# A change to a kernel

A Trainium2 kernel in raw Bass. Each change is traced through the code before it is run; then its result is given, and at the end why.

## The inputs

The reference program's inputs, by name, type and shape:

~~~text
x: float32 [1, 128, 256, 256]
L0_conv_nonbatched_bias: float32 [1, 8, 256, 256]
L0_conv_Wq: float32 [256, 256]
L0_conv_Wk: float32 [256, 256]
L0_conv_Wv: float32 [256, 256]
L0_conv_Wg: float32 [256, 256]
L0_conv_gating_bias: float32 [256]
L0_conv_Wo: float32 [256, 256]
L0_conv_bo: float32 [256]
L1_conv_mask: float32 [1, 128, 256]
L1_conv_nonbatched_bias: float32 [1, 8, 256, 256]
L1_conv_w_qkv: float32 [768, 256]
L1_conv_w_gate: float32 [256, 256]
L1_conv_gating_bias: float32 [256]
L1_conv_w_o: float32 [256, 256]
L1_conv_b_o: float32 [256]
~~~

## The kernel

This version passes the check below. Parts that the changes do not touch are left out, as marked.

~~~python
import concourse.bass as bass
import concourse.mybir as mybir
from contextlib import ExitStack
ROWS, TOK, CH, HEADS, HC = 128, 256, 256, 8, 32
P = 128
CT = CH // P
TT = TOK // P
HG = HEADS // 4
# ... lines 9 to 14 stand in the diff
MASK_ROW = 96
# ... lines 16 to 22 stand in the diff
UNROLL = 4
FIRST_LOOP, LAST_LOOP = 8, 124
def place(h):
    return h % 4 * HG + h // 4
class Row:
    def __init__(self, layer, turns, off):
        self.layer, self.turns, self.off = layer, turns, off
    def plus(self, n):
        return Row(self.layer, self.turns, self.off + n)
    def active(self):
        return not isinstance(self.turns, int) or 0 <= self.off < ROWS
    def index(self):
        return self.turns * UNROLL + self.off
    def ring(self, n):
        return self.off % n
    def count(self, per_row, c):
        return self.turns * (UNROLL * per_row) + ((self.off + self.layer * ROWS) * per_row + c)
    def lap(self, n, per_lap, c):
        return self.turns * (UNROLL // n * per_lap) + ((self.off + self.layer * ROWS) // n * per_lap + c)
def slots(engine, layer, body):
    for s in range(-2, FIRST_LOOP):
        body(Row(layer, 0, s))
# ... lines 45 to 51 stand in the diff
        return
    engine.wait_ge(sem, value)
    if passed is not None and not isinstance(value, int):
        engine.sem_inc(passed, 1)
def build(nc, a, out):
    f32, f16 = mybir.dt.float32, mybir.dt.float16
    ALU, ACT = mybir.AluOpType, mybir.ActivationFunctionType
    x1 = nc.dram_tensor("layer0_out", (CH, ROWS * TOK), f32, kind="Internal").ap()
    mask_dram = nc.dram_tensor("mask_pieces", (ROWS, 2, TOK), f16, kind="Internal").ap()
    src = [a["xT"], x1]
    dst = [x1, out]
    ctx = ExitStack()
    with ctx:
        def sb(name, shape, dt):
            return ctx.enter_context(nc.sbuf_tensor(name, shape, dt))
        def sem(name):
            return ctx.enter_context(nc.semaphore(name))
        bias_q = sb("bias_q", [P, HEADS, TT, TOK], f32)
        bias_k = sb("bias_k", [P, HEADS, TT, TOK], f32)
        w_hi = [[sb(f"w_hi{l}{m}", [P, CT, CH], f16) for m in "qkvg"] for l in range(2)]
        w_lo = [[sb(f"w_lo{l}{m}", [P, CT, CH], f16) for m in "qkvg"] for l in range(2)]
        w_out_hi = [sb(f"w_out_hi{l}", [P, CT, CH], f16) for l in range(2)]
# ... lines 74 to 82 stand in the diff
        mask_pc = sb("mask_pc", [P, 2, TOK], f16)
        stats = sb("stats", [P, CT, ROWS, 6], f32)
        mean_var = sb("mean_var", [P, CT, 2], f32)
# ... lines 86 to 94 left out
        x_lo = sb("x_lo", [P, 2, CT, TOK], f16)
        qk_f32 = [sb(f"{m}_f32", [P, 2, HG, TOK], f32) for m in "qk"]
        qk_hi = [sb(f"{m}_hi", [P, 2, HG, TOK], f16) for m in "qk"]
# ... lines 98 to 114 stand in the diff
        attn = sb("attn", [P, 2, CT, TOK], f32)
        y = sb("y", [P, 2, CT, TOK], f32)
# ... lines 117 to 122 left out
            return ctx.enter_context(nc.psum_tensor(name, [P, 2, TOK], f32))
        max_bank = [bank(f"max_bank{i}") for i in range(2)]
# ... lines 125 to 131 stand in the diff
        w_out_in = sem("w_out_in")
        stack_init, mask_out = sem("stack_init"), sem("mask_out")
        stat_in = [sem(f"stat_in{i}") for i in range(2)]
        stat_used, w_hi_ready, w_lo_ready = sem("stat_used"), sem("w_hi_ready"), sem("w_lo_ready")
        zeroed, mask_fine_ready, gate_bias_ready = sem("zeroed"), sem("mask_fine_ready"), sem("gate_bias_ready")
        mask_step = sem("mask_step")
        norm_v, norm_c, norm_avg, norm_std = sem("norm_v"), sem("norm_c"), sem("norm_avg"), sem("norm_std")
        x_loaded = [sem(f"x_loaded{i}") for i in range(2)]
        x_norm_ready, x_hi_ready, x_lo_ready = sem("x_norm_ready"), sem("x_hi_ready"), sem("x_lo_ready")
        q_psum, k_psum, g_psum, v_psum = sem("q_psum"), sem("k_psum"), sem("g_psum"), sem("v_psum")
        qk_psum = [q_psum, k_psum]
        qk_hi_ready = [sem("q_hi_ready"), sem("k_hi_ready")]
        qk_f32_ready = [sem("q_f32_ready"), sem("k_f32_ready")]
# ... lines 145 to 171 stand in the diff
        @block.sync
        def _(sp):
            sp.dma_start(group_avg[:, :], a["group_avg"]).then_inc(const_in, 16)
            sp.dma_start(ident[:, :], a["ident"]).then_inc(const_in, 16)
            for i, n in enumerate(("L0_conv_gating_bias", "L1_conv_gating_bias")):
                sp.dma_start(gate_bias[:, i, :], a[n]).then_inc(const_in, 16)
            for i, n in enumerate(("L0_conv_bo", "L1_conv_b_o")):
                sp.dma_start(out_bias[:, i, :], a[n]).then_inc(const_in, 16)
# ... lines 180 to 184 left out
            for i in range(2):
                sp.dma_start(x_stat[i], channel_major(a["xT"], i * STAT_TOK, STAT_TOK)).then_inc(stat_in[i], 16)
            with sp.Fori(1, STAT_LOADS // 2) as c:
                for i in range(2):
                    wait(sp, stat_used, 2 * c + (i - 1), sp_passed)
                    sp.dma_start(x_stat[i], channel_major(a["xT"], c * (2 * STAT_TOK) + i * STAT_TOK, STAT_TOK)
                                 ).then_inc(stat_in[i], 16)
            sp.dma_start(mask_row[:, :], a["mask"]).then_inc(mask_in, 16)
            sp.dma_start(mask_bias[:, :, :], a["mask_k"]).then_inc(mask_in, 16)
            sp.wait_ge(zeroed, 4)
            for i in range(4):
                sp.dma_start(stack[1][MASK_ROW:MASK_ROW + 4, i], a["k_rows"]).then_inc(stack_init, 16)
            sp.wait_ge(mask_step, 3)
            sp.dma_start(mask_dram.rearrange("b r t -> b (r t)"), mask_pc[:, :, :].rearrange("p r t -> p (r t)")
                         ).then_inc(mask_out, 16)
            sp.wait_ge(mask_out, 16)
            sp.wait_ge(stack_init, 64)
            def load_bias_q(l):
                if l:
                    sp.wait_ge(max_done, 8 * ROWS)
                sp.dma_start(bias_q[:, :, :, :], a["bias_q"][l]).then_inc(bias_q_in, 16)
            def load_bias_k(l):
                if l:
                    sp.wait_ge(logits_ready, 8 * ROWS)
# ... lines 209 to 211 left out
            def slot(s):
                l = s.layer
                r = s.plus(2)
                if r.active():
# ... lines 216 to 228 stand in the diff
                    sp.dma_start(channel_major(dst[l], r.index() * TOK, TOK), y[:, i]).then_inc(y_out[i], 16)
                r = s
                if r.active():
                    i, b = r.ring(4), r.ring(2)
                    wait(sp, exp_psum, r.plus(-4).count(8, 8), sp_passed)
                    if l == 1:
                        sp.dma_start(stack[0][MASK_ROW:MASK_ROW + 2, i], a["q_rows"]).then_inc(stack_in[i], 16)
                        sp.dma_start(stack[1][MASK_ROW:MASK_ROW + 2, i],
                                     mask_dram[bass.ds(r.index(), 1)].rearrange("o r t -> (o r) t")
                                     .unsqueeze(1).broadcast_to([2, HEADS, TOK])).then_inc(stack_in[i], 16)
                    for m, part, ready, where in ((0, qk_hi, qk_hi_ready, (0, 1)), (1, qk_hi, qk_hi_ready, (0, 2)),
                                                  (0, qk_lo, qk_lo_ready, (2,)), (1, qk_lo, qk_lo_ready, (1,))):
# ... lines 241 to 253 stand in the diff
                        load_bias_k(0)
                    if l == 0 and s.off == ROWS + 1:
# ... lines 256 to 258 left out
                    if l == 1 and s.off == 1:
                        for i in range(2):
                            sp.wait_ge(y_out[i], 16 * (ROWS // 2))
                        sp.wait_ge(stats_ready, ROWS)
            for l in range(2):
                if l:
                    for i in range(2):
                        sp.wait_ge(y_out[i], 16 * (ROWS // 2 - 2))
                slots(sp, l, slot)
            for i in range(2):
                sp.wait_ge(y_out[i], 16 * ROWS)
        @block.gpsimd
        def _(pool):
            pool.memset(ones[:, :], 1.0).then_inc(zeroed, 1)
# ... lines 273 to 302 stand in the diff
                                       ).then_inc(gated_lo_ready, 1)
                r = s.plus(-3)
# ... lines 305 to 307 left out
                if r.active():
                    i = r.ring(2)
                    wait(pool, x_norm_ready, r.count(1, 1))
# ... lines 311 to 322 stand in the diff
                wait(pool, qk_hi_ready[m], r.count(1, 1), pool_passed)
                q = r.plus(-2)
                wait(pool, stack_in[q.ring(4)], stack_full(q), pool_passed)
                pool.tensor_tensor(qk_lo[m][:, b], qk_f32[m][:, b], qk_hi[m][:, b], ALU.subtract
                                   ).then_inc(qk_lo_ready[m], 1)
            def key_sum(r, g):
                wait(pool, probs_ready, r.count(4, 2 * g + 2), pool_passed)
                wait(pool, den_psum, r.plus(-1).count(2, g + 1), pool_passed)
                pr = probs[:, r.ring(2), 4 * g:4 * (g + 1)]
                pool.tensor_tensor(probs_sum[:, g], pr[:, :, 0, :], pr[:, :, 1, :], ALU.add).then_inc(sum_ready, 1)
# ... lines 333 to 335 left out
        def _(act):
# ... lines 337 to 342 left out
            for l in range(2):
                act.activation(w_out_hi[l][:, :, :], w_out_stage[:, l], ACT.Copy, scale=W_SCALE).then_inc(w_hi_ready, 1)
            def exponentials(r, g, tiles):
                l, i = r.layer, r.ring(2)
                if 0 in tiles:
                    wait(act, logits_ready, r.count(8, 4 * g + 4), act_passed)
                for t in tiles:
                    pr = probs[:, i, 4 * g:4 * (g + 1), t, :]
                    if l:
                        act.activation(pr, pr, ACT.Exp, bias=mask_bias[:, bass.ds(r.index(), 1), t]
                                       ).then_inc(probs_ready, 1)
                    else:
                        act.activation(pr, pr, ACT.Exp).then_inc(probs_ready, 1)
            def split(r, m):
                b = r.ring(2)
                ps = (pa, pb)[m]
                scale = (SCALING if m == 0 else 1.0) / W_SCALE
                act.wait_ge(qk_psum[m], r.count(1, 1))
                q = r.plus(-2)
                wait(act, stack_in[q.ring(4)], stack_full(q))
                wait(act, qk_lo_ready[m], r.plus(-2).count(1, 1))
                act.activation(qk_hi[m][:, b], ps[:, :, :], ACT.Copy, scale=scale).then_inc(qk_hi_ready[m], 1)
# ... lines 365 to 378 stand in the diff
                    if r.off == 0 and isinstance(r.turns, int):
                        act.wait_ge(norm_v, 6 * (l + 1))
                        act.wait_ge(w_lo_ready, 10)
                    wait(act, x_lo_ready, r.plus(-2).count(1, 1))
                    act.wait_ge(x_loaded[i], r.lap(2, 16, 16))
                    for c in range(CT):
# ... lines 385 to 401 stand in the diff
                    act.wait_ge(x_norm_ready, r.count(1, 1))
# ... lines 403 to 451 stand in the diff
            for l in range(2):
                for m in range(4):
# ... lines 454 to 472 left out
            for t in (mask_bias[:, :, :], mask_row[:, :]):
                op = dve.tensor_scalar(t, t, -1.0, 1e9, ALU.add, ALU.mult)
            op.then_inc(mask_step, 1)
# ... lines 476 to 486 stand in the diff
                    dve.wait_ge(stats_ready, ROWS)
                else:
# ... lines 489 to 493 left out
                dve.tensor_tensor(centred[:, :], pa[:, 0, 0:CT], mean_var[:, :, 0], ALU.subtract).then_inc(norm_v, 1)
                dve.tensor_scalar(neg_mean[:, :], pa[:, 0, 0:CT], -1.0, None, ALU.mult)
                dve.wait_ge(norm_v, 6 * l + 2)
                dve.tensor_tensor(centred[:, :], centred[:, :], centred[:, :], ALU.mult).then_inc(norm_v, 1)
                dve.wait_ge(norm_v, 6 * l + 3)
                dve.tensor_tensor(mean_var[:, :, 1], mean_var[:, :, 1], centred[:, :], ALU.add).then_inc(norm_c, 1)
                dve.wait_ge(norm_avg, 2 * l + 2)
                dve.tensor_scalar(spread[:, :], pb[:, 0, 0:CT], GN_EPS, None, ALU.add).then_inc(norm_v, 1)
                dve.wait_ge(norm_std, l + 1)
                dve.reciprocal(rstd[:, :], std[:, :]).then_inc(norm_v, 1)
                dve.wait_ge(norm_v, 6 * l + 5)
                dve.tensor_tensor(shift_x[:, :], neg_mean[:, :], rstd[:, :], ALU.mult).then_inc(norm_v, 1)
            def maxima(r, h):
                i = r.ring(2)
# ... lines 508 to 514 stand in the diff
                                                  in1=bias_q[:, h, t, :], scale=1.0 / FINE, scalar=-3.0e38,
                                                  op0=ALU.add, op1=ALU.max, accum_out=row_max[:, i, t, place(h):place(h) + 1])
                op.then_inc(max_done, 1)
            def logits(r, h):
                if h == 0 and isinstance(r.turns, int) and r.off == 0:
                    dve.wait_ge(bias_k_in, 16 * (r.layer + 1))
                dve.wait_ge(exp_psum, r.count(8, h + 1))
                if h % 4 == 0:
                    wait(dve, av_psum, r.plus(-2).count(2, h // 4 + 1))
# ... lines 524 to 585 stand in the diff
        @block.tensor
        def _(pe):
            pe.wait_ge(const_in, 96)
            pe.wait_ge(zeroed, 4)
            pe.wait_ge(w_lo_ready, 10)
            def project(r, m, ps, tile, last):
                l, b = r.layer, r.ring(2)
                terms = [(w, x, c) for w, x in ((w_hi, x_hi), (w_lo, x_hi), (w_hi, x_lo)) for c in range(CT)]
                cut = slice(tile * P, (tile + 1) * P)
                for n, (w, x, c) in enumerate(terms):
                    if m == 2:
                        lhs, rhs = x[:, b, c, cut], w[l][m][:, c, :]
                    else:
                        lhs, rhs = w[l][m][:, c, cut], x[:, b, c, :]
                    op = pe.matmul(ps[:, tile, :], lhs, rhs, start=(n == 0), stop=(n == len(terms) - 1))
                if last is not None:
                    op.then_inc(last, 1)
            def logits(r, h, of_max):
                i = r.ring(4)
                q, k = stack[0][:, i, place(h)], stack[1][:, i, place(h)]
                if of_max:
                    wait(pe, max_done, r.count(8, h - 1))
# ... lines 608 to 610 left out
                else:
                    wait(pe, logits_ready, r.count(8, h - 1))
                    n, bank_, done = EXP_K, exp_bank[h % 2], exp_psum
# ... lines 614 to 649 stand in the diff
                terms = [(w, g, e) for w, g in ((w_out_hi, gated_hi), (w_out_lo, gated_hi), (w_out_hi, gated_lo))
                         for e in range(CT)]
                for n, (w, g, e) in enumerate(terms):
                    op = pe.matmul(pa[:, o, :], w[l][:, e, o * P:(o + 1) * P], g[:, b, e, :],
                                   start=(n == 0), stop=(n == len(terms) - 1))
                if o == CT - 1:
# ... lines 656 to 661 stand in the diff
                            i = r.ring(4)
                            pe.wait_ge(stack_in[i], stack_full(r))
                        logits(r, step, True)
                    h = (step + EXP_LAG) % 8
# ... lines 666 to 687 stand in the diff
                        pe.wait_ge(x_hi_ready, s.count(1, 1))
# ... lines 689 to 730 stand in the diff
                pe.wait_ge(norm_c, l + 1)
                pe.matmul(pb[:, 0, 0:CT], group_avg[:, :], mean_var[:, :, 1], start=True, stop=True).then_inc(norm_avg, 1)
                slots(pe, l, slot)
def kernel(**inputs):
# ... lines 735 to 745 left out
    bias = np.stack([get("L0_conv_nonbatched_bias")[0], get("L1_conv_nonbatched_bias")[0]])
# ... lines 747 to 751 left out
    arrays = {
        "xT": x,
        "w_proj": np.stack([np.stack([by_channel(ws[0]), by_channel(ws[1]), ws[2].T, ws[3].T]) for ws in projections]),
        "w_out": np.stack([get("L0_conv_Wo").T, get("L1_conv_w_o").T]),
        "bias_q": bias.reshape(2, HEADS, TT, P, TOK).transpose(0, 3, 1, 2, 4),
        "bias_k": bias.reshape(2, HEADS, TOK, TT, P).transpose(0, 4, 1, 3, 2),
# ... lines 758 to 764 stand in the diff
    for name in ("L0_conv_gating_bias", "L1_conv_gating_bias", "L0_conv_bo", "L1_conv_b_o"):
        arrays[name] = get(name).reshape(CT, P).T
# ... lines 767 to 774 left out
~~~

## The check

Each version is built for the chip and then run in the instruction-level simulator with its race detector on. The run must end, and the outputs must be finite and agree with the reference within bounds. A version can fail by a data race, a semaphore race, a deadlock, NaN or inf, wrong values, a read of memory that it has not written, or a refusal by the build. The simulator fills memory that was never written with NaN and refuses most reads of bytes that still belong to an earlier tile.

## Change 1, to the kernel above

~~~diff
--- before.py
+++ after.py
@@ -9,6 +9,7 @@
 GROUP = 8
 W_SCALE = 256.0
 GATED_SCALE = 16.0
+V_SCALE = GATED_SCALE / 2
 SCALING = HC ** -0.5
 COARSE = 2.0 ** 15
 FINE = 8.0
@@ -16,7 +17,6 @@
 MAX_K = (96, 98)
 EXP_K = 100
 GN_EPS = 1e-5
-GATE_CAP = 1e15
 STAT_TOK = 2048
 STAT_LOADS = ROWS * TOK // STAT_TOK
 EXP_LAG = 4
@@ -45,7 +45,7 @@
     with engine.Fori(FIRST_LOOP // UNROLL, LAST_LOOP // UNROLL) as turns:
         for u in range(UNROLL):
             body(Row(layer, turns, u))
-    for s in range(LAST_LOOP, ROWS + 6):
+    for s in range(LAST_LOOP, ROWS + 5):
         body(Row(layer, 0, s))
 def wait(engine, sem, value, passed=None):
     if isinstance(value, int) and value <= 0:
@@ -74,9 +74,9 @@
         w_out_lo = [sb(f"w_out_lo{l}", [P, CT, CH], f16) for l in range(2)]
         out_bias = sb("out_bias", [P, 2, CT], f32)
         gate_bias = sb("gate_bias", [P, 2, CT], f32)
-        neg_gate_bias = sb("neg_gate_bias", [P, 2, CT], f32)
+        half_gate_bias = sb("half_gate_bias", [P, 2, CT], f32)
         group_avg = sb("group_avg", [P, P], f32)
-        ident = sb("ident", [P, P], f16)
+        ident = sb("ident", [P, P], f32)
         ones = sb("ones", [P, HC], f32)
         mask_bias = sb("mask_bias", [P, ROWS, TT], f32)
         mask_row = sb("mask_row", [P, TOK], f32)
@@ -98,17 +98,16 @@
         qk_lo = [sb(f"{m}_lo", [P, 2, HG, TOK], f16) for m in "qk"]
         stack = [sb(f"{m}_stack", [P, 4, HEADS, TOK], f16) for m in "qk"]
         v_sb = sb("v_sb", [P, 4, TT, CH], f32)
-        gate_exp = sb("gate_exp", [P, 4, HG, TOK], f32)
+        gate_tanh = sb("gate_tanh", [P, 4, HG, TOK], f32)
         row_max = sb("row_max", [P, 2, TT, HEADS], f32)
-        max_pc = sb("max_pc", [P, 2, TT, 4, HEADS], f16)
-        shift = sb("shift", [4 * HEADS, 2, TT, P], f16)
+        coarse = sb("coarse", [HEADS, 2, TOK], f16)
+        fine = sb("fine", [HEADS, 2, TOK], f16)
         probs = sb("probs", [P, 2, HEADS, TT, TOK], f32)
         probs_sum = sb("probs_sum", [P, HG, 4, TOK], f32)
-        denom = sb("denom", [P, 2, HG, TOK], f32)
-        log_den = sb("log_den", [P, HG, TOK], f32)
-        recip = sb("recip", [P, HG, TOK], f32)
-        newton = sb("newton", [P, HG, TOK], f32)
-        recip_neg = sb("recip_neg", [P, HG, TOK], f32)
+        avg = sb("avg", [P, HG, TOK], f32)
+        den_turned = sb("den_turned", [P, HG * TOK], f32)
+        recip_part = sb("recip_part", [P, HG * TOK // HC], f32)
+        recip = sb("recip", [P, HG * TOK], f32)
         gated = sb("gated", [P, 2, HG, TOK], f32)
         gated_hi = sb("gated_hi", [P, 2, HG, TOK], f16)
         gated_lo = sb("gated_lo", [P, 2, HG, TOK], f16)
@@ -125,7 +124,7 @@
         exp_bank = [bank(f"exp_bank{i}") for i in range(2)]
         pa, pb = bank("proj_a"), bank("proj_b")
         av_bank, den_bank = bank("av_bank"), bank("den_bank")
-        shift_ps = pb[:, :, :].rearrange("p a t -> p (a t)").bitcast(f16)
+        shift_ps = pb[0:HEADS, 0, :]
         sp_passed, pool_passed, act_passed, dve_passed = (sem(f"{e}_passed") for e in ("sp", "pool", "act", "dve"))
         const_in, w_in, mask_in = sem("const_in"), sem("w_in"), sem("mask_in")
         bias_q_in, bias_k_in = sem("bias_q_in"), sem("bias_k_in")
@@ -145,27 +144,32 @@
         qk_lo_ready = [sem("q_lo_ready"), sem("k_lo_ready")]
         stack_in = [sem(f"stack_in{i}") for i in range(4)]
         STACK_INC = [6 * 16, 8 * 16]
-        v_ready, gate_ready, gate_capped = sem("v_ready"), sem("gate_ready"), sem("gate_capped")
+        v_ready, gate_ready = sem("v_ready"), sem("gate_ready")
         max_psum, max_done = sem("max_psum"), sem("max_done")
         coarse_ready, fine_ready = sem("coarse_ready"), sem("fine_ready")
-        shift_psum, shift_ready = sem("shift_psum"), sem("shift_ready")
+        shift_psum = sem("shift_psum")
         shift_in = [sem(f"shift_in{i}") for i in range(4)]
+        SHIFT_INC = [2 * 16, 3 * 16]
         exp_psum, logits_ready = sem("exp_psum"), sem("logits_ready")
         probs_ready, sum_ready = sem("probs_ready"), sem("sum_ready")
         av_psum, den_psum = sem("av_psum"), sem("den_psum")
-        denom_ready, log_ready, recip_ready = sem("denom_ready"), sem("log_ready"), sem("recip_ready")
-        newton_ready, recip_neg_ready = sem("newton_ready"), sem("recip_neg_ready")
+        avg_ready, den_left = sem("avg_ready"), sem("den_left")
+        recip_part_ready, recip_ready = sem("recip_part_ready"), sem("recip_ready")
         gated_ready, out_psum = sem("gated_ready"), sem("out_psum")
         gated_hi_ready, gated_lo_ready = sem("gated_hi_ready"), sem("gated_lo_ready")
         res_in = [sem(f"res_in{i}") for i in range(2)]
         out_left = sem("out_left")
         y_ready, stats_ready = sem("y_ready"), sem("stats_ready")
         y_out = [sem(f"y_out{i}") for i in range(2)]
-        def stack_full(r):
-            inc = STACK_INC[r.layer]
+        def ring4_full(r, incs):
+            inc = incs[r.layer]
             if not r.active():
                 return 0
-            return r.turns * inc + (r.off // 4 * inc + r.layer * (ROWS // 4) * STACK_INC[0] + inc)
+            return r.turns * inc + (r.off // 4 * inc + r.layer * (ROWS // 4) * incs[0] + inc)
+        def stack_full(r):
+            return ring4_full(r, STACK_INC)
+        def shift_full(r):
+            return ring4_full(r, SHIFT_INC)
         def channel_major(x, first, n):
             return x.rearrange("(c p) t -> p c t", p=P)[:, :, bass.ds(first, n)]
         block = ctx.enter_context(nc.Block())
@@ -216,13 +220,25 @@
                     i = r.ring(2)
                     wait(sp, x_norm_ready, r.plus(-2).count(1, 1), sp_passed)
                     sp.dma_start(x_in[:, i], channel_major(src[l], r.index() * TOK, TOK)).then_inc(x_loaded[i], 16)
+                r = s.plus(-4)
+                if r.active():
+                    i = r.ring(2)
+                    wait(sp, y_out[i], r.plus(-2).lap(2, 16, 16), sp_passed)
+                    if l == 0:
+                        wait(sp, stats_ready, r.plus(-2).count(1, 1), sp_passed)
+                    sp.dma_start(y[:, i], channel_major(src[l], r.index() * TOK, TOK)).then_inc(res_in[i], 16)
                 r = s.plus(-2)
                 if r.active():
-                    i = r.ring(4)
-                    wait(sp, shift_ready, r.count(1, 1), sp_passed)
-                    sp.dma_start(stack[0][MASK_ROW:MASK_ROW + 4, i],
-                                 shift[:, r.ring(2)].rearrange("h t q -> h (t q)")).then_inc(shift_in[i], 16)
-                r = s.plus(-6)
+                    i, b = r.ring(4), r.ring(2)
+                    wait(sp, coarse_ready, r.count(1, 1), sp_passed)
+                    if l == 1:
+                        sp.dma_start(stack[0][MASK_ROW:MASK_ROW + 2, i], a["k_rows"][0:2]).then_inc(shift_in[i], 16)
+                    sp.dma_start(stack[0][MASK_ROW + 2:MASK_ROW + 3, i], coarse[:, b].unsqueeze(0)
+                                 ).then_inc(shift_in[i], 16)
+                    wait(sp, fine_ready, r.count(1, 1), sp_passed)
+                    sp.dma_start(stack[0][MASK_ROW + 3:MASK_ROW + 4, i], fine[:, b].unsqueeze(0)
+                                 ).then_inc(shift_in[i], 16)
+                r = s.plus(-5)
                 if r.active():
                     i = r.ring(2)
                     wait(sp, y_ready, r.count(1, 1), sp_passed)
@@ -241,13 +257,6 @@
                         wait(sp, ready[m], r.count(1, 1), sp_passed)
                         for w in where:
                             sp.dma_start(stack[m][HC * w:HC * (w + 1), i], part[m][:, b]).then_inc(stack_in[i], 16)
-                r = s.plus(-4)
-                if r.active():
-                    i = r.ring(2)
-                    wait(sp, y_out[i], r.plus(-2).lap(2, 16, 16), sp_passed)
-                    if l == 0:
-                        wait(sp, stats_ready, r.plus(-2).count(1, 1), sp_passed)
-                    sp.dma_start(y[:, i], channel_major(src[l], r.index() * TOK, TOK)).then_inc(res_in[i], 16)
                 if isinstance(s.turns, int):
                     if l == 0 and s.off == -1:
                         load_bias_q(0)
@@ -273,30 +282,29 @@
             for m in range(2):
                 pool.wait_ge(zeroed, m + 1)
                 pool.memset(stack[m][MASK_ROW:P, :, :, :], 0.0).then_inc(zeroed, 1)
-            pool.wait_ge(zeroed, 3)
-            pool.memset(max_pc[:, :, :, :, :], 0.0).then_inc(zeroed, 1)
             pool.wait_ge(const_in, 96)
-            pool.tensor_scalar(neg_gate_bias[:, :, :], gate_bias[:, :, :], -1.0, 1.0, ALU.mult, ALU.mult
+            pool.tensor_scalar(half_gate_bias[:, :, :], gate_bias[:, :, :], 0.5, 1.0, ALU.mult, ALU.mult
                                ).then_inc(gate_bias_ready, 1)
             def slot(s):
-                l = s.layer
+                r = s.plus(-5)
+                if r.active():
+                    i = r.ring(2)
+                    wait(pool, res_in[i], r.lap(2, 16, 16))
+                    wait(pool, out_left, r.count(1, 1), pool_passed)
+                    pool.tensor_tensor(y[:, i], y[:, i], attn[:, i], ALU.add).then_inc(y_ready, 1)
                 r = s.plus(-3)
                 if r.active():
                     key_sum(r, 0)
-                r = s.plus(-4)
-                if r.active():
-                    wait(pool, recip_neg_ready, r.plus(-1).count(1, 1))
-                    wait(pool, denom_ready, r.count(1, 1))
-                    wait(pool, recip_ready, r.count(1, 1), pool_passed)
-                    pool.tensor_tensor(newton[:, :, :], denom[:, r.ring(2)], recip[:, :, :], ALU.mult
-                                       ).then_inc(newton_ready, 1)
                 if s.active():
                     low_half(s, 0)
-                if s.active():
                     low_half(s, 1)
                 r = s.plus(-4)
                 if r.active():
                     b = r.ring(2)
+                    wait(pool, avg_ready, r.count(1, 1))
+                    wait(pool, recip_ready, r.count(1, 1), pool_passed)
+                    pool.tensor_tensor(gated[:, b].rearrange("p g t -> p (g t)"), avg[:, :, :].rearrange("p g t -> p (g t)"),
+                                       recip[:, :], ALU.mult).then_inc(gated_ready, 1)
                     wait(pool, out_psum, r.plus(-2).count(1, 1))
                     wait(pool, gated_hi_ready, r.count(1, 1), pool_passed)
                     pool.tensor_tensor(gated_lo[:, b], gated[:, b], gated_hi[:, b], ALU.subtract
@@ -311,12 +319,6 @@
                     wait(pool, g_psum, r.plus(-2).count(1, 1))
                     wait(pool, x_hi_ready, r.count(1, 1), pool_passed)
                     pool.tensor_tensor(x_lo[:, i], x_norm[:, i], x_hi[:, i], ALU.subtract).then_inc(x_lo_ready, 1)
-                r = s.plus(-5)
-                if r.active():
-                    i = r.ring(2)
-                    wait(pool, res_in[i], r.lap(2, 16, 16))
-                    wait(pool, out_left, r.count(1, 1), pool_passed)
-                    pool.tensor_tensor(y[:, i], y[:, i], attn[:, i], ALU.add).then_inc(y_ready, 1)
             def low_half(r, m):
                 b = r.ring(2)
                 wait(pool, qk_f32_ready[m], r.count(1, 1), pool_passed)
@@ -365,14 +367,25 @@
                 act.activation(qk_f32[m][:, b], ps[:, :, :], ACT.Copy, scale=scale).then_inc(qk_f32_ready[m], 1)
             def slot(s):
                 l = s.layer
+                r = s.plus(-5)
+                if r.active():
+                    i = r.ring(2)
+                    act.wait_ge(out_psum, r.count(1, 1))
+                    wait(act, y_ready, r.plus(-2).count(1, 1))
+                    for c in range(CT):
+                        op = act.activation(attn[:, i, c], pa[:, c, :], ACT.Identity, bias=out_bias[:, l, c:c + 1],
+                                            scale=1.0 / (W_SCALE * GATED_SCALE))
+                    op.then_inc(out_left, 1)
                 r = s.plus(-2)
                 if r.active():
                     i = r.ring(2)
                     act.wait_ge(shift_psum, r.count(1, 1))
                     q = r.plus(-2)
-                    wait(act, shift_in[q.ring(4)], q.lap(4, 16, 16))
-                    act.activation(shift[:, i].rearrange("h t q -> h (t q)"), shift_ps[0:4 * HEADS, 0:TOK], ACT.Copy
-                                   ).then_inc(shift_ready, 1)
+                    wait(act, shift_in[q.ring(4)], shift_full(q))
+                    act.activation(coarse[:, i], shift_ps, ACT.Copy, scale=-FINE / COARSE).then_inc(coarse_ready, 1)
+                r = s.plus(-3)
+                if r.active():
+                    exponentials(r, 0, [1])
                 r = s.plus(1)
                 if r.active():
                     i = r.ring(2)
@@ -385,17 +398,22 @@
                         op = act.activation(x_norm[:, i, c], x_in[:, i, c], ACT.Identity,
                                             bias=shift_x[:, c:c + 1], scale=rstd[:, c:c + 1])
                     op.then_inc(x_norm_ready, 1)
-                r = s.plus(-4)
-                if r.active():
-                    act.wait_ge(denom_ready, r.count(1, 1))
-                    act.activation(log_den[:, :, :], denom[:, r.ring(2)], ACT.Ln).then_inc(log_ready, 1)
-                r = s.plus(-4)
-                if r.active():
-                    act.wait_ge(log_ready, r.count(1, 1))
-                    wait(act, recip_neg_ready, r.plus(-1).count(1, 1))
-                    act.activation(recip[:, :, :], log_den[:, :, :], ACT.Exp, scale=-1.0).then_inc(recip_ready, 1)
                 if s.active():
                     split(s, 0)
+                    split(s, 1)
+                r = s.plus(-3)
+                if r.active():
+                    exponentials(r, 1, [0, 1])
+                if s.active():
+                    act.wait_ge(v_psum, s.count(1, 1))
+                    wait(act, av_psum, s.plus(-4).count(2, 2))
+                    act.activation(v_sb[:, s.ring(4)], pa[:, :, :], ACT.Copy, scale=V_SCALE / W_SCALE).then_inc(v_ready, 1)
+                r = s.plus(-4)
+                if r.active():
+                    b = r.ring(2)
+                    act.wait_ge(gated_ready, r.count(1, 1))
+                    wait(act, out_psum, r.plus(-2).count(1, 1))
+                    act.activation(gated_hi[:, b], gated[:, b], ACT.Copy).then_inc(gated_hi_ready, 1)
                 r = s.plus(1)
                 if r.active():
                     i = r.ring(2)
@@ -403,49 +421,22 @@
                     wait(act, g_psum, r.plus(-2).count(1, 1))
                     act.activation(x_hi[:, i], x_norm[:, i], ACT.Copy).then_inc(x_hi_ready, 1)
                 if s.active():
-                    split(s, 1)
-                r = s.plus(-3)
-                if r.active():
-                    exponentials(r, 1, [0])
-                r = s.plus(-4)
-                if r.active():
-                    b = r.ring(2)
-                    act.wait_ge(gated_ready, r.count(1, 1))
-                    wait(act, out_psum, r.plus(-2).count(1, 1))
-                    act.activation(gated_hi[:, b], gated[:, b], ACT.Copy).then_inc(gated_hi_ready, 1)
-                r = s.plus(-3)
-                if r.active():
-                    exponentials(r, 1, [1])
-                if s.active():
-                    act.wait_ge(v_psum, s.count(1, 1))
-                    wait(act, av_psum, s.plus(-4).count(2, 2))
-                    act.activation(v_sb[:, s.ring(4)], pa[:, :, :], ACT.Copy, scale=1.0 / W_SCALE).then_inc(v_ready, 1)
-                if s.active():
                     if s.off == 0 and isinstance(s.turns, int) and l == 0:
                         act.wait_ge(gate_bias_ready, 1)
                     act.wait_ge(g_psum, s.count(1, 1))
-                    wait(act, denom_ready, s.plus(-4).count(1, 1))
+                    wait(act, avg_ready, s.plus(-4).count(1, 1))
                     for g in range(HG):
-                        op = act.activation(gate_exp[:, s.ring(4), g], pb[:, g, :], ACT.Exp,
-                                            bias=neg_gate_bias[:, l, g:g + 1], scale=-1.0 / W_SCALE)
+                        op = act.activation(gate_tanh[:, s.ring(4), g], pb[:, g, :], ACT.Tanh,
+                                            bias=half_gate_bias[:, l, g:g + 1], scale=0.5 / W_SCALE)
                     op.then_inc(gate_ready, 1)
-                r = s.plus(-4)
-                if r.active():
-                    i = r.ring(2)
-                    act.wait_ge(out_psum, r.count(1, 1))
-                    wait(act, y_ready, r.plus(-2).count(1, 1))
-                    for c in range(CT):
-                        op = act.activation(attn[:, i, c], pa[:, c, :], ACT.Identity, bias=out_bias[:, l, c:c + 1],
-                                            scale=1.0 / (W_SCALE * GATED_SCALE))
-                    op.then_inc(out_left, 1)
                 r = s.plus(-2)
                 if r.active():
-                    exponentials(r, 0, [0, 1])
+                    exponentials(r, 0, [0])
             for l in range(2):
                 act.wait_ge(norm_avg, 2 * l + 2)
                 act.wait_ge(norm_v, 6 * l + 4)
                 act.activation(std[:, :], spread[:, :], ACT.Sqrt).then_inc(norm_std, 1)
-                act.preload_act_table_set("natural_log_exp_and_others")
+                act.preload_act_table_set("exp_and_others")
                 slots(act, l, slot)
         @block.vector
         def _(dve):
@@ -476,11 +467,10 @@
             dve.wait_ge(mask_step, 1)
             dve.tensor_scalar(mask_pc[:, 0, :], mask_row[:, :], 1.0 / COARSE, None, ALU.mult).then_inc(mask_step, 1)
             dve.wait_ge(mask_step, 2)
-            fine = mask_row
-            dve.scalar_tensor_tensor(out=fine[:, :], in0=mask_pc[:, 0, :], scalar=-COARSE, in1=mask_row[:, :],
+            dve.scalar_tensor_tensor(out=mask_row[:, :], in0=mask_pc[:, 0, :], scalar=-COARSE, in1=mask_row[:, :],
                                      op0=ALU.mult, op1=ALU.add).then_inc(mask_fine_ready, 1)
             dve.wait_ge(mask_fine_ready, 1)
-            dve.tensor_scalar(mask_pc[:, 1, :], fine[:, :], 1.0 / FINE, None, ALU.mult).then_inc(mask_step, 1)
+            dve.tensor_scalar(mask_pc[:, 1, :], mask_row[:, :], 1.0 / FINE, None, ALU.mult).then_inc(mask_step, 1)
             def normalisation(l):
                 chunks = ROWS if l else ROWS * TOK // 512
                 if l:
@@ -508,7 +498,7 @@
                 if h == 0 and isinstance(r.turns, int) and r.off == 0:
                     dve.wait_ge(bias_q_in, 16 * (r.layer + 1))
                 if h == 0:
-                    wait(dve, fine_ready, r.plus(-2).count(1, 1))
+                    wait(dve, shift_psum, r.plus(-2).count(1, 1))
                 wait(dve, max_psum, r.count(8, h + 1), dve_passed)
                 for t in range(TT):
                     op = dve.tensor_tensor_reduce(out=max_bank[h % 2][:, t, :], in0=max_bank[h % 2][:, t, :],
@@ -524,62 +514,57 @@
                     wait(dve, sum_ready, r.plus(-2).count(2, h // 4 + 1))
                 dve.tensor_tensor(probs[:, r.ring(2), h], exp_bank[h % 2][:, :, :], bias_k[:, h], ALU.add
                                   ).then_inc(logits_ready, 1)
+            def fine_shift(r):
+                i = r.ring(2)
+                dve.wait_ge(coarse_ready, r.count(1, 1))
+                dve.scalar_tensor_tensor(out=fine[:, i], in0=coarse[:, i], scalar=COARSE / FINE, in1=shift_ps,
+                                         op0=ALU.mult, op1=ALU.add).then_inc(fine_ready, 1)
+            def gated_average(r):
+                dve.wait_ge(av_psum, r.count(2, 2))
+                dve.wait_ge(gate_ready, r.count(1, 1))
+                wait(dve, gated_ready, r.plus(-1).count(1, 1))
+                dve.scalar_tensor_tensor(out=avg[:, :, :], in0=gate_tanh[:, r.ring(4)], scalar=1.0,
+                                         in1=av_bank[:, :, :], op0=ALU.add, op1=ALU.mult).then_inc(avg_ready, 1)
+            def turn_denominator(r):
+                dve.wait_ge(den_psum, r.count(2, 2))
+                dve.transpose(den_turned[:, :], den_bank[:, :, :].rearrange("p g t -> p (g t)")).then_inc(den_left, 1)
+            def invert(r):
+                dve.wait_ge(den_left, r.count(1, 1))
+                dve.reciprocal(recip_part[:, :], den_turned[:, :].rearrange("p (b o) -> p b o", o=HC)[:, :, 0]
+                               ).then_inc(recip_part_ready, 1)
+            def turn_reciprocal(r):
+                dve.wait_ge(recip_part_ready, r.count(1, 1))
+                dve.transpose(recip[:, :].rearrange("p (b o) -> p b o", o=HC),
+                              recip_part[:, :].unsqueeze(2).broadcast_to([P, HG * TOK // HC, HC])
+                              ).then_inc(recip_ready, 1)
             def slot(s):
                 l = s.layer
                 for step in range(8):
-                    r = s.plus(-1)
-                    if r.active():
-                        maxima(r, step)
-                    r = s.plus(-4)
-                    if step == 4 and r.active():
-                        dve.wait_ge(newton_ready, r.count(1, 1))
-                        dve.scalar_tensor_tensor(out=recip_neg[:, :, :], in0=newton[:, :, :], scalar=-2.0,
-                                                 in1=recip[:, :, :], op0=ALU.add, op1=ALU.mult
-                                                 ).then_inc(recip_neg_ready, 1)
+                    if s.plus(-1).active():
+                        maxima(s.plus(-1), step)
+                    if step == 2 and s.plus(-2).active():
+                        fine_shift(s.plus(-2))
+                    if step == 3 and s.plus(-4).active():
+                        turn_denominator(s.plus(-4))
                     h = (step + EXP_LAG) % 8
                     r = s.plus(-3 if step < 8 - EXP_LAG else -2)
                     if r.active():
                         logits(r, h)
-                    r = s.plus(-1)
-                    if step == 7 and r.active():
-                        i = r.ring(2)
-                        dve.wait_ge(max_done, r.count(8, 8))
-                        wait(dve, shift_psum, r.plus(-2).count(1, 1))
-                        dve.tensor_scalar(max_pc[:, i, :, 2, :], row_max[:, i], -FINE / COARSE, None, ALU.mult
-                                          ).then_inc(coarse_ready, 1)
-                        dve.wait_ge(coarse_ready, r.count(1, 1))
-                        dve.scalar_tensor_tensor(out=max_pc[:, i, :, 3, :], in0=max_pc[:, i, :, 2, :], scalar=COARSE / FINE, in1=row_max[:, i],
-                                                 op0=ALU.mult, op1=ALU.add).then_inc(fine_ready, 1)
-                    r = s.plus(-6)
-                    if step in (2, 6) and l == 0 and r.active():
+                    r = s.plus(-4)
+                    if r.active():
+                        if step == 2:
+                            gated_average(r)
+                        if step == 3:
+                            invert(r)
+                        if step == 4:
+                            turn_reciprocal(r)
+                    r = s.plus(-5)
+                    if step in (5, 6) and l == 0 and r.active():
                         dve.wait_ge(y_ready, r.count(1, 1))
-                        c = (step - 2) // 4
+                        c = step - 5
                         op = dve.bn_stats(stats[:, c, bass.ds(r.index(), 1), :], y[:, r.ring(2), c])
                         if c == CT - 1:
                             op.then_inc(stats_ready, 1)
-                    r = s.plus(-1)
-                    if step == 5 and r.active():
-                        dve.wait_ge(gate_ready, r.count(1, 1))
-                        g = gate_exp[:, r.ring(4)]
-                        dve.tensor_scalar(g, g, GATE_CAP, None, ALU.min).then_inc(gate_capped, 1)
-                    r = s.plus(-4)
-                    if step == 1 and r.active():
-                        i = r.ring(2)
-                        dve.wait_ge(den_psum, r.count(2, 2))
-                        dve.wait_ge(gate_capped, r.count(1, 1))
-                        wait(dve, newton_ready, r.plus(-2).count(1, 1))
-                        wait(dve, log_ready, r.plus(-2).count(1, 1))
-                        dve.scalar_tensor_tensor(out=denom[:, i], in0=gate_exp[:, r.ring(4)], scalar=1.0,
-                                                 in1=den_bank[:, :, :], op0=ALU.add, op1=ALU.mult
-                                                 ).then_inc(denom_ready, 1)
-                    if step == 4 and r.active():
-                        i = r.ring(2)
-                        dve.wait_ge(recip_neg_ready, r.count(1, 1))
-                        dve.wait_ge(av_psum, r.count(2, 2))
-                        wait(dve, gated_lo_ready, r.plus(-2).count(1, 1))
-                        dve.scalar_tensor_tensor(out=gated[:, i], in0=av_bank[:, :, :], scalar=-GATED_SCALE,
-                                                 in1=recip_neg[:, :, :], op0=ALU.mult, op1=ALU.mult
-                                                 ).then_inc(gated_ready, 1)
             for l in range(2):
                 normalisation(l)
                 slots(dve, l, slot)
@@ -614,36 +599,32 @@
                     for t in range(TT):
                         op = pe.matmul(bank_[:, t, :], k[0:n, t * P:(t + 1) * P], q[0:n, :], start=True, stop=True)
                 op.then_inc(done, 1)
-            def average(r, g, tiles):
-                if 0 in tiles:
-                    pe.wait_ge(probs_ready, r.count(4, 2 * g + 2))
-                    pe.wait_ge(v_ready, r.count(1, 1))
-                    if g == 0:
-                        wait(pe, gated_ready, r.plus(-1).count(1, 1))
-                for t in tiles:
+            def average(r, g):
+                pe.wait_ge(probs_ready, r.count(4, 2 * g + 2))
+                pe.wait_ge(v_ready, r.count(1, 1))
+                if g == 0:
+                    wait(pe, avg_ready, r.plus(-1).count(1, 1))
+                for t in range(TT):
                     for j in range(4):
                         h = 4 * g + j
                         op = pe.matmul(av_bank[HC * j:HC * (j + 1), g, :], v_sb[:, r.ring(4), t, HC * h:HC * (h + 1)],
                                        probs[:, r.ring(2), h, t, :], start=(t == 0), stop=(t == TT - 1))
-                if TT - 1 in tiles:
-                    op.then_inc(av_psum, 1)
-            def denominator(r, g):
+                op.then_inc(av_psum, 1)
                 pe.wait_ge(sum_ready, r.count(2, g + 1))
                 if g == 0:
-                    wait(pe, denom_ready, r.plus(-1).count(1, 1))
+                    wait(pe, den_left, r.plus(-1).count(1, 1))
                 for j in range(4):
                     op = pe.matmul(den_bank[HC * j:HC * (j + 1), g, :], ones[:, :], probs_sum[:, g, j, :],
                                    start=True, stop=True)
                 op.then_inc(den_psum, 1)
             def maxima_rows(r):
-                pe.wait_ge(fine_ready, r.count(1, 1))
+                pe.wait_ge(max_done, r.count(8, 8))
                 if r.plus(1).active():
                     pe.wait_ge(gate_ready, r.plus(1).count(1, 1))
-                wait(pe, shift_ready, r.plus(-1).count(1, 1))
+                wait(pe, fine_ready, r.plus(-1).count(1, 1))
                 i = r.ring(2)
                 for t in range(TT):
-                    op = pe.transpose(shift_ps[0:4 * HEADS, t * P:(t + 1) * P],
-                                      max_pc[:, i, t].rearrange("p a h -> p (a h)"), ident[:, :])
+                    op = pe.transpose(shift_ps[:, t * P:(t + 1) * P], row_max[:, i, t], ident[:, :])
                 op.then_inc(shift_psum, 1)
             def output(r, o):
                 l, b = r.layer, r.ring(2)
@@ -656,6 +637,9 @@
                     op.then_inc(out_psum, 1)
             def slot(s):
                 for step in range(8):
+                    r = s.plus(-2)
+                    if step == 1 and r.active():
+                        maxima_rows(r)
                     r = s.plus(-1)
                     if r.active():
                         if step == 0:
@@ -666,22 +650,19 @@
                     r = s.plus(-3 if step < 8 - EXP_LAG else -2)
                     if r.active():
                         if h == 0:
-                            pe.wait_ge(shift_in[r.ring(4)], r.lap(4, 16, 16))
+                            pe.wait_ge(shift_in[r.ring(4)], shift_full(r))
                         logits(r, h, False)
-                    if step == 0:
-                        r = s.plus(-5)
-                        if r.active():
-                            output(r, 1)
-                        r = s.plus(-4)
-                        if r.active():
-                            denominator(r, 1)
-                    if step == 1:
-                        r = s.plus(-2)
-                        if r.active():
-                            maxima_rows(r)
-                        r = s.plus(-4)
-                        if r.active():
-                            average(r, 1, range(TT))
+                    r = s.plus(-5)
+                    if step == 0 and r.active():
+                        if r.plus(4).active():
+                            pe.wait_ge(v_ready, r.plus(4).count(1, 1))
+                        wait(pe, out_left, r.plus(-1).count(1, 1))
+                        pe.wait_ge(gated_lo_ready, r.count(1, 1))
+                        output(r, 0)
+                        output(r, 1)
+                    r = s.plus(-4)
+                    if step == 1 and r.active():
+                        average(r, 1)
                     if step == 2 and s.active():
                         wait(pe, out_left, s.plus(-5).count(1, 1))
                         wait(pe, v_ready, s.plus(-1).count(1, 1))
@@ -689,42 +670,23 @@
                         pe.wait_ge(x_lo_ready, s.count(1, 1))
                         project(s, 0, pa, 0, None)
                         project(s, 0, pa, 1, q_psum)
-                    if step == 3:
-                        if s.active():
-                            wait(pe, gate_ready, s.plus(-1).count(1, 1))
-                            wait(pe, shift_ready, s.plus(-2).count(1, 1))
-                            project(s, 1, pb, 0, None)
-                            project(s, 1, pb, 1, k_psum)
-                    if step == 4:
-                        r = s.plus(-3)
-                        if r.active():
-                            denominator(r, 0)
-                        if s.active():
-                            pe.wait_ge(qk_f32_ready[0], s.count(1, 1))
-                            project(s, 2, pa, 0, None)
-                    if step == 5 and s.active():
+                    if step == 3 and s.active():
+                        wait(pe, gate_ready, s.plus(-1).count(1, 1))
+                        wait(pe, fine_ready, s.plus(-2).count(1, 1))
+                        project(s, 1, pb, 0, None)
+                        project(s, 1, pb, 1, k_psum)
+                    if step == 4 and s.active():
+                        pe.wait_ge(qk_f32_ready[0], s.count(1, 1))
+                        project(s, 2, pa, 0, None)
                         project(s, 2, pa, 1, v_psum)
+                    r = s.plus(-3)
+                    if step == 5 and r.active():
+                        average(r, 0)
+                    if step == 6 and s.active():
                         pe.wait_ge(qk_f32_ready[1], s.count(1, 1))
                         project(s, 3, pb, 0, None)
-                    if step == 6:
-                        if s.active():
-                            project(s, 3, pb, 1, g_psum)
-                        r = s.plus(-3)
-                        if r.active():
-                            average(r, 0, [0])
-                    if step == 7:
-                        r = s.plus(-3)
-                        if r.active():
-                            average(r, 0, [1])
-                        r = s.plus(-4)
-                        if r.active():
-                            if s.active():
-                                pe.wait_ge(v_ready, s.count(1, 1))
-                            else:
-                                pe.wait_ge(v_ready, (s.layer + 1) * ROWS)
-                                wait(pe, out_left, r.plus(-1).count(1, 1))
-                            pe.wait_ge(gated_lo_ready, r.count(1, 1))
-                            output(r, 0)
+                    if step == 7 and s.active():
+                        project(s, 3, pb, 1, g_psum)
             for l in range(2):
                 pe.wait_ge(norm_v, 6 * l + 1)
                 pe.matmul(pa[:, 0, 0:CT], group_avg[:, :], mean_var[:, :, 0], start=True, stop=True).then_inc(norm_avg, 1)
@@ -758,7 +720,7 @@
         "mask": mask,
         "mask_k": mask.reshape(ROWS, TT, P).transpose(2, 0, 1),
         "group_avg": np.kron(np.eye(P // GROUP, dtype=np.float32), np.full((GROUP, GROUP), 1.0 / GROUP, np.float32)),
-        "ident": np.eye(P, dtype=np.float16),
+        "ident": np.eye(P, dtype=np.float32),
         "k_rows": stack_rows,
         "q_rows": mask_rows,
     }
~~~

### Trace

1. Hunks in order.
- Constants: `V_SCALE` added, `GATE_CAP` removed. The last slot becomes `ROWS + 4`.
- Buffers: `half_gate_bias`, f32 `ident`, `gate_tanh`, `coarse`, `fine`, `avg`, `den_turned` and `recip_part` arrive, and `recip` becomes `[P, HG * TOK]`. `max_pc`, `shift`, `denom`, `log_den`, `newton` and `recip_neg` go.
- PSUM: `shift_ps` becomes `pb[0:HEADS, 0, :]`.
- Semaphores: `avg_ready`, `den_left`, `recip_part_ready` and `SHIFT_INC` arrive. `ring4_full` is factored out.
- SP: residual load moved up, shift rows sent as two or three DMAs, y store at -5.
- Pool: `max_pc` memset removed with its wait and increment, y add moved first, gated product moved here.
- ACT: reordered; coarse piece, tanh gate, other table set.
- DVE: fine piece, gated average, transposed reciprocal.
- PE: `average` with the denominator merged in, `maxima_rows` in f32, `output` at -5.
- Host: f32 identity.

2. Slot range. Loop rows are 8..123 and the tail is 124..132. The deepest offset is -5, and 132 - 5 = 127, so the last row is output, stored and given its `bn_stats`.

3. Shift chain on `pb`. `maxima_rows(s-2)` waits for `max_done` count(8,8), which DVE reaches in slot s-1 step 7, and for `gate_ready(s-1)`. ACT writes `coarse`, DVE waits for `coarse_ready` and writes `fine`, and PE step 3 waits for `fine_ready` of s-2 before rewriting `pb`. Could `coarse` or `fine` be overwritten while its DMA reads it? ACT waits `shift_full(q)` with q = r-2, which counts every DMA of that row (32 in layer 0, 48 in layer 1), and DVE follows through `coarse_ready`. For row 4·turns+off the formula gives turns + off//4 + 1 uses of its ring slot, which is correct.

4. Stack rows. In layer 1, `k_rows[0:2]` overwrites stack[0] rows 96:98, which the maxima matmuls read. `coarse_ready(r)` follows `shift_psum`, `max_done` and `max_psum`, so those reads are over. Rows 98 and 99 against row r-4: SP waited for its eight `exp_psum` before filling the ring slot. The contents of `stack_rows` are left out. The source `coarse[:, b].unsqueeze(0)` puts the partition step in dim 1 behind a size-1 dim. The Trainium skill (DMA: Bandwidth & Descriptors) warns that a non-leading dim stepping partitions is mis-addressed. Whether the builder drops the size-1 dim is not shown, so this stays open.

5. Gate and value scale. v carries 8 and (tanh + 1) is twice the sigmoid, so the average carries 16, which is `GATED_SCALE`. The output scale still divides by it. On the table set, the Trainium skill (ScalarE: Activation LUTs) lists tanh in `exp_and_others`; Sqrt runs before the preload.

6. Reciprocal. `den_bank` holds 32 equal rows per quadrant. The block transpose gives `den_turned[32j+p, 32b+o]` = D_j[32b+p], and column o = 0 gives [P, 16]. The broadcast, transposed back, gives 1/D_j[32b+p'] on every row. `den_left` and `recip_part_ready` are waited for before each read. Is `recip` overwritten before Pool has read it? `gated_average` at step 2 waited for `gated_ready(r-1)`, and `turn_reciprocal` is at step 4 of the same queue. Whether the builder takes a step-0 input to `dve.transpose` is not shown.

7. Average and output. `average(s-3, 0)` waits for `avg_ready(s-4)` and `den_left(s-4)`, both signalled by DVE steps 2 and 3. `output(s-5)` waits for `v_ready(s-1)`, `out_left(s-6)` and `gated_lo_ready(s-5)`, so `pa` is free. At s = 129..132 `v_ready` is skipped, but slot 128 already waited for row 127.

8. Steady-state order. SP slot s needs `stats_ready(s-6)`, which DVE gives in slot s-1 step 6. ACT's second exponentials need DVE step 3, which needs PE steps 1 and 3; these need `sum_ready` from Pool slot s-1 and `fine_ready` from DVE step 2. Pool's product needs DVE step 4, which needs `shift_in(s-2)` from SP. No cycle turns up in the slots.

9. Setup: who raises `zeroed`, and does the removed Pool block carry a count? Before, `pool.memset(ones[:, :], 1.0).then_inc(zeroed, 1)` gives 1. The loop `for m in range(2)` with `pool.memset(stack[m][MASK_ROW:P, :, :, :], 0.0).then_inc(zeroed, 1)` gives 2 and 3. Then `pool.wait_ge(zeroed, 3)` and `pool.memset(max_pc[...], 0.0).then_inc(zeroed, 1)` give 4. After the change the last pair is gone, and the total is 3.

10. Waiters on `zeroed`. SP has `sp.wait_ge(zeroed, 4)` before the `k_rows` loads, and PE has `pe.wait_ge(zeroed, 4)` before its first matmul. Neither line is in the diff, so both still ask for 4. Could a left-out line supply the fourth increment? The printed producers made exactly 4 before, and Pool's own waits at 1, 2 and 3 count only its own memsets. Another producer would let increments meet those waits in either order, and the earlier version passed the race detector. None of the new Pool lines increments `zeroed`; the next one, `half_gate_bias`, raises `gate_bias_ready`.

11. Consequence. SP stops at 3 of 4, so `stack_init`, `mask_out`, the bias loads and every x load in the slots never happen. PE stops before `norm_avg`, so ACT and DVE stop at the first normalisation and Pool at its first slot wait. Nothing can raise `zeroed` again, on any schedule.

12. Weighing. The certain fault is the missing fourth increment, met in setup before any slot runs. The size-1 leading DMA dim and the broadcast transpose are possible build questions, but no printed line condemns them. The forecast is a hang on `zeroed`.

Verdict before the run: it deadlocks (chance of passing: 3 in 100).

### Result

The version was refused by the build.

~~~text
ValueError: I-138: neuron-cc cannot compile the DMA traced at kernel.py:236. Its source access pattern on coarse is [[1, 1], [512, 8], [1, 256]] ([step, count] in elements, after Bass reshaped it to match the other side), starting at element 0. Dim 0 has a step of 1, but dim 0 on SB visits partitions, which are 512 elements apart in this tensor. To stay inside one partition, make that partition dim 0 with a count of 1 and put the steps in later dims, for example tile[p : p + 1, :].rearrange("o (a b) -> o a b", b=...). To visit several partitions, step a multiple of 512 elements, or issue one DMA for each step of dim 0.
  line 735, in kernel: r = run_bass_kernel_spmd(nc, [{"in_" + name: v for name, v in arrays.items()}], core_ids=[0])
~~~

## Trying a fix

Step 4 left open whether the size-1 dim would be dropped. The build keeps it: `coarse[:, b].unsqueeze(0)` becomes [[1, 1], [512, 8], [1, 256]], with step 1 in the partition dim and 8 partitions, 512 elements apart, in dim 1. The change's new line brings this in, and `fine` repeats it. Each head's 256 elements need a legal partition slice on both sides. One DMA per head is used. Sixteen such DMAs replace two, so `SHIFT_INC` must become 256 and 272. Steps 9 to 11 also hold: only three printed memsets raise `zeroed`, so the SP and PE waits must ask for 3.

~~~diff
--- before.py
+++ after.py
@@ -150,5 +150,5 @@
         shift_psum = sem("shift_psum")
         shift_in = [sem(f"shift_in{i}") for i in range(4)]
-        SHIFT_INC = [2 * 16, 3 * 16]
+        SHIFT_INC = [2 * HEADS * 16, (2 * HEADS + 1) * 16]
         exp_psum, logits_ready = sem("exp_psum"), sem("logits_ready")
         probs_ready, sum_ready = sem("probs_ready"), sem("sum_ready")
@@ -196,5 +196,5 @@
             sp.dma_start(mask_row[:, :], a["mask"]).then_inc(mask_in, 16)
             sp.dma_start(mask_bias[:, :, :], a["mask_k"]).then_inc(mask_in, 16)
-            sp.wait_ge(zeroed, 4)
+            sp.wait_ge(zeroed, 3)
             for i in range(4):
                 sp.dma_start(stack[1][MASK_ROW:MASK_ROW + 4, i], a["k_rows"]).then_inc(stack_init, 16)
@@ -234,9 +234,11 @@
                     if l == 1:
                         sp.dma_start(stack[0][MASK_ROW:MASK_ROW + 2, i], a["k_rows"][0:2]).then_inc(shift_in[i], 16)
-                    sp.dma_start(stack[0][MASK_ROW + 2:MASK_ROW + 3, i], coarse[:, b].unsqueeze(0)
-                                 ).then_inc(shift_in[i], 16)
+                    for h in range(HEADS):
+                        sp.dma_start(stack[0][MASK_ROW + 2:MASK_ROW + 3, i, h], coarse[h:h + 1, b]
+                                     ).then_inc(shift_in[i], 16)
                     wait(sp, fine_ready, r.count(1, 1), sp_passed)
-                    sp.dma_start(stack[0][MASK_ROW + 3:MASK_ROW + 4, i], fine[:, b].unsqueeze(0)
-                                 ).then_inc(shift_in[i], 16)
+                    for h in range(HEADS):
+                        sp.dma_start(stack[0][MASK_ROW + 3:MASK_ROW + 4, i, h], fine[h:h + 1, b]
+                                     ).then_inc(shift_in[i], 16)
                 r = s.plus(-5)
                 if r.active():
@@ -572,5 +574,5 @@
         def _(pe):
             pe.wait_ge(const_in, 96)
-            pe.wait_ge(zeroed, 4)
+            pe.wait_ge(zeroed, 3)
             pe.wait_ge(w_lo_ready, 10)
             def project(r, m, ps, tile, last):
~~~

Every new transfer has one partition and 256 contiguous elements on both sides, so no partition step remains in a later dim. The full counts match 16 DMAs in layer 0 and 17 in layer 1, and three memsets meet the setup waits. The largest `shift_in` value becomes 32 * (256 + 272) = 16896, whose legality is not shown. The broadcast input of `dve.transpose` and the contents of `k_rows` remain the main risks. A pass is somewhat more likely than not. Chance of passing: 60 in 100.

The patched version failed with a data race.

~~~text
RaceCondition: Serialization hazard (Pool instruction with Q7 core 0 writing SBUF partitions 96-111 then Pool instruction with Q7 core 6 writing SBUF partitions 96-111): the earlier instruction is Pool instruction #7 and engine Pool is only synchronized with Pool instructions through #6 when the current instruction issues; two Q7 cores both reading, or both writing, the same 16 SBUF partitions at the same time can corrupt data and hang the Pool engine (seen on trn2 hardware). Make the Pool engine wait for the earlier instruction's completion before it issues the current one.
Earlier instruction:
I-1570 :  PL Memset wait:S[zeroed]>=2 out=[dt.float16@k_stack_set+786432:[[8192, 32], [1, 8192]]] mode=Const constant=0  update:S[zeroed]++1
Current instruction:
[cut]
~~~

### A second try, on top of the first

The build now accepts the per-head transfers, so the first fault is gone; a second, which it hid, shows. The message's earlier instruction, #7, is the Pool memset of `k_stack` on 32 partitions, waiting for `zeroed` >= 2. Cores count from its start partition, so core 0 writes partitions 96-111. The current instruction is cut; it is likely the next printed Pool one, the `half_gate_bias` `tensor_scalar`, whose core 6 writes 96-111 of its 128 partitions. Pool is synchronized only through #6. Change 1 removed `pool.wait_ge(zeroed, 3)` with the `max_pc` memset, yet that wait also separated #7 from later Pool work. The repair restores the wait alone, before the `tensor_scalar`. The other two memset boundaries keep their waits at 1 and 2.

~~~diff
--- before.py
+++ after.py
@@ -286,4 +286,5 @@
                 pool.memset(stack[m][MASK_ROW:P, :, :, :], 0.0).then_inc(zeroed, 1)
             pool.wait_ge(const_in, 96)
+            pool.wait_ge(zeroed, 3)
             pool.tensor_scalar(half_gate_bias[:, :, :], gate_bias[:, :, :], 0.5, 1.0, ALU.mult, ALU.mult
                                ).then_inc(gate_bias_ready, 1)
~~~

Pool issues `half_gate_bias` only after all three memsets complete, so cores 0 and 6 cannot write 96-111 together. The three increments precede the wait in Pool's own order, so it adds no deadlock. Later printed Pool operations start at partition 0 and keep one core mapping. The race stopped the run in setup, so the slot order, the shift counts and the numerical result are still untested; another hidden fault remains possible. Chance of passing: 71 in 100.

The patched version passed the check.

The pass confirms the per-head transfers with their counts, the `zeroed` waits at 3 and Pool's restored wait, as a set; it was not run on a chip. No run tested the lowered waits alone. Together the patches cure the refused DMAs, the waits at 4 and the Pool race, and Pool's wait is no more order than needed. It gives up the change's single transfer per piece: sixteen small DMAs a row now stand where two did. No printed line shows another place to mend.

## Why change 1 failed

The rule that decides the build error is in the message: dim 0 of an SBUF access pattern visits partitions, so its step must be a whole number of partition rows, here a multiple of 512 elements. The rule cited in step 4 is related: the partition comes from dim 0 only. The replaced source, `shift[:, r.ring(2)].rearrange("h t q -> h (t q)")`, kept partitions in dim 0.

The second rule is that Pool's program order does not hold its Q7 cores together. Cores are counted from the operand's start partition, so two Pool instructions with different start partitions can put two cores on the same 16 partitions. Where both cores read, or both write, those partitions, the later one must wait for the earlier one's completion. The Trainium skill (GPSIMD Engine Reference) says that consecutive Pool instructions are no barrier between cores. Before the change, `pool.wait_ge(zeroed, 3)` stood between the last `stack` memset and the `max_pc` memset, and gave that order.

By the printed lines, the two setup waits at 4 are a separate fault, which only a run could meet.

On a chip. The build refuses this version, so no program exists and nothing reaches a chip.

The trace in hindsight. Step 4 found the right line, `coarse[:, b].unsqueeze(0)`, and the right rule, then left it open because "Whether the builder drops the size-1 dim is not shown". The [step, count] list was never written out, although the warning cited there already describes partitions stepped by a non-leading dim.

Step 12 then ranked the missing `zeroed` increment first. A build question precedes any run, so the open item should have weighed more than "no printed line condemns them" allowed.

Step 9 saw `pool.wait_ge(zeroed, 3)` go with the `max_pc` memset but counted increments only. Step 10 noted that Pool's waits count its own memsets, and did not ask what the third wait had ordered: the `stack` memset on partitions 96 to 127 against the next Pool instruction, which starts at partition 0.

The count in steps 9 to 11 is sound for the printed lines: three increments against two waits for 4. Step 10's reason for ruling out a left-out producer goes too far: an increment that is ordered after a wait is safe, so another producer need not have raced. No run reached that hang. Step 6's doubt about the broadcast input to `dve.transpose` is answered, since the patched version keeps it and passes.

To carry over. When a change gives a DMA a new SBUF operand, write out its [step, count] list after every `unsqueeze` or `rearrange` and check that dim 0 is still the partition dim. Settle that before ranking faults that only a run could meet. When a wait is deleted with the instruction behind it, ask what else it ordered, on Pool also between instructions with different start partitions.
